# A change to a kernel

A Trainium2 kernel in raw Bass. Each change is traced through the code before it is run; then its result is given, and at the end why.

## The inputs

From the reference program:

~~~python
kernel_name = 'mk_adj_resnorm_d1_adj_r2_8d99d3'
~~~

The reference program's inputs, by name, type and shape:

~~~text
x: float32 [2048, 256]
adj: int32 [2048, 2048]
nodemask: int32 [2048]
L0_gnn_h_target: float32 [2048, 256]
L0_gnn_ln1_scale: float32 [256]
L0_gnn_ln1_bias: float32 [256]
L0_gnn_Wq: float32 [256, 256]
L0_gnn_bq: float32 [256]
L0_gnn_Wk: float32 [256, 256]
L0_gnn_bk: float32 [256]
L0_gnn_Wv: float32 [256, 256]
L0_gnn_bv: float32 [256]
L0_gnn_Wo: float32 [256, 256]
L0_gnn_bo: float32 [256]
L0_gnn_ln2_scale: float32 [256]
L0_gnn_ln2_bias: float32 [256]
L0_gnn_W1: float32 [256, 1024]
L0_gnn_W2: float32 [1024, 256]
~~~

## The kernel

This version passes the check below. Parts that the changes do not touch are left out, as marked.

~~~python
from contextlib import ExitStack
import concourse.bass as bass
from concourse import mybir
ALU = mybir.AluOpType
ACT = mybir.ActivationFunctionType
AX = mybir.AxisListType
F32 = mybir.dt.float32
F16 = mybir.dt.float16
BF16 = mybir.dt.bfloat16
I32 = mybir.dt.int32
U32 = mybir.dt.uint32
P = 128
EPS = 1e-5
NEG = -1e30
LOWEST = -3.0e38
ds = bass.ds
def graph_attention(nc, x, adj, nodemask, h_target, ln1_scale, ln1_bias, Wq, bq, Wk, bk, Wv, bv, Wo, bo,
                    ln2_scale, ln2_bias, W1, W2, out):
    N, D = x.shape
    H = 8
    HD = D // H
    DF = W1.shape[1]
    TILES = N // P
    DK = D // P
    FK = DF // P
    CH = 512
    CT = CH // P
    CHUNKS = N // CH
    Q_SCALE = 1.0 / float(HD) ** 0.5
    KV = 2 * D
    TAB = 3 * D
    SLOTS = [16, 8, 7, 6, 5, 5, 5, 4, 4, 4, 3, 3, 3, 2, 2, 2]
    CLASSES = [9, 8, 7, 6, 5, 4, 3, 2]
    NCLS = len(CLASSES)
    ROOM = [P * sum(s >= d for s in SLOTS) for d in CLASSES]
    ORDER = list(range(TILES - 1, -1, -1))
    PICKS = 16
    EXT = 2 + PICKS
    COLS = sum(2 + s for s in SLOTS)
    col_of = [sum(2 + s for s in SLOTS[:i]) for i in range(TILES)]
    QUARTERS = 4
    QT = TILES // QUARTERS
    UB = 4
    CW = P // UB
    SEG = 128
    SEGS = N // SEG
    KEY = 4096
    CELLS = QUARTERS * UB
    AR = 4
    ER = 8
    TR = 9
    CR = 3
    YR = 2
    LEAD = 3
    PIECE = 5
    FIRST_ROWS, STEP_ROWS = 15, 6.5
    RING = 62
    HALF = N // 2
    HPG = 4
    GROUPS = H // HPG
    LR = 4
    DENSE_UNITS = TILES * H
    ctx = ExitStack()
    with ctx:
        def sb(name, shape, dt=F32):
            return ctx.enter_context(nc.sbuf_tensor(name, shape, dt))
        def sem(name):
            return ctx.enter_context(nc.semaphore(name))
        kv_dram = nc.dram_tensor("kv_scratch", (N + 1, KV), F32).ap()
        tab_dram = nc.dram_tensor("tab_scratch", (N, TAB), F32).ap()
        ctx_dram = nc.dram_tensor("ctx_scratch", (N, D), F32).ap()
        ident = sb("ident", [P, P])
        minus_half = sb("minus_half", [P, CT])
        mean_ones = sb("mean_ones", [P, CW])
        code_weights = sb("code_weights", [P, CW], BF16)
        ones_bf = sb("ones_bf", [P, P], BF16)
        below = sb("below", [P, P], BF16)
        numbers = sb("numbers", [P, P], I32)
        classes = sb("classes", [P, NCLS], I32)
        room = sb("room", [1, NCLS])
        target_number = sb("target_number", [P, CELLS], I32)
        node_i = sb("node_i", [P, TILES], I32)
        node = sb("node", [P, TILES])
        node_target = sb("node_target", [P, QUARTERS, UB], I32)
        ln1_col = sb("ln1_col", [P, 2, DK])
        ln2_col = sb("ln2_col", [P, 2, DK])
        stats = sb("stats", [P, 2, CT, 6])
        moments = sb("moments", [P, 2, CT, 2])
        minus_mean = sb("minus_mean", [P, 2, CT])
        var_eps = sb("var_eps", [P, 2, CT])
        rstd = sb("rstd", [P, 2, CT])
        shift = sb("shift", [P, 2, CT])
        v_total = sb("v_total", [P, D])
        row_zero = sb("row_zero", [1, KV])
        bias_rows = sb("bias_rows", [P, KV], BF16)
        cand = sb("cand", [P, 2, SEGS * 8])
        cand_i = sb("cand_i", [P, SEGS * 8], I32)
        cand_source = sb("cand_source", [P, SEGS * 8], I32)
        ext = sb("ext", [P, CELLS, EXT])
        found = sb("found", [P, CELLS, PICKS])
        tally = sb("tally", [P, 2, CELLS])
        capped = sb("capped", [P, CELLS], I32)
        in_class = sb("in_class", [P, NCLS, CELLS], BF16)
        class_total = sb("class_total", [P, P], BF16)
        ranks = sb("ranks", [P, NCLS, CELLS])
        rank = sb("rank", [P, CELLS])
        rank_i = sb("rank_i", [P, CELLS], I32)
        rank_hi = sb("rank_hi", [P, CELLS], I32)
        rank_lo = sb("rank_lo", [P, CELLS], I32)
        places = sb("places", [P, COLS], U32)
        place_mask = sb("place_mask", [P, COLS])
        place_value = sb("place_value", [P, COLS])
        tally_row = sb("tally_row", [P, 1])
        crowded = sb("crowded", [1, NCLS])
        faults = sb("faults", [1, 2])
        edge_total = sb("edge_total", [1, 1])
        dense_flag = sb("dense_flag", [1, 1], I32)
        w1_sb = sb("w1_sb", [P, DK, DF])
        w2_sb = sb("w2_sb", [P, FK, D])
        wo_sb = sb("wo_sb", [P, DK, D])
        tab = sb("tab", [P, TR, TAB])
        logits = sb("logits", [P, 3, SLOTS[0], H])
        top = sb("top", [P, H])
        total = sb("total", [P, H])
        inverse = sb("inverse", [P, H])
        context = sb("context", [P, CR, D])
        ctx_t = sb("ctx_t", [P, 2, DK, P])
        res = sb("res", [P, 2, D])
        h2 = sb("h2", [P, 2, D])
        h2_t = sb("h2_t", [P, 2, DK, P])
        gelu_t = sb("gelu_t", [P, 2, FK, P])
        y_sum = sb("y_sum", [P, 2, D])
        y_out = sb("y_out", [P, YR, D])
        stats_late = sb("stats_late", [P, 2, 6])
        moments_late = sb("moments_late", [P, 2, 2, 2])
        var_late = sb("var_late", [P, 2, 2])
        rstd_late = sb("rstd_late", [P, 2, 2])
        shift_late = sb("shift_late", [P, 2, 2])
        bits = gelu_t[:, 1, 0:FK // 2, :].bitcast(I32)
        vals = gelu_t[:, 1, FK // 2:FK, :]
        no_use = gelu_t[:, 0, :, :].rearrange("p a b -> p (a b)").bitcast(BF16)
        arena = sb("arena", [P, RING * KV])
        adj_sb = arena[:, 0:AR * N].bitcast(I32).rearrange("p (r n) -> p r n", r=AR)
        at = AR * N
        edges = arena[:, at:at + ER * N // 2].bitcast(BF16).rearrange("p (r n) -> p r n", r=ER)
        at += ER * N // 2
        row_number = arena[0:1, at - 2 * N:at].bitcast(I32).rearrange("p (r n) -> p r n", r=2)
        bias_part = arena[0:1, at - 4 * N:at - 4 * N + KV // 2].bitcast(BF16)
        tok = arena[:, at:at + 4 * CT * D].rearrange("p (s r c d) -> p s r c d", s=2, r=2, c=CT)
        hi_hot = arena[:, at:at + CELLS * TILES].rearrange("p (c n) -> p c n", c=CELLS)
        lo_hot = arena[:, at + 256:at + 256 + CELLS * P // 2].bitcast(F16).rearrange("p (c n) -> p c n", c=CELLS)
        spread = arena[:, at + 1280:at + 1280 + CELLS * COLS // 2].bitcast(F16).rearrange("p (c n) -> p c n", c=CELLS)
        at += 4 * CT * D
        h_t = arena[:, at:at + 4 * DK * CH].rearrange("p (s r k n) -> p s r k n", s=2, r=2, k=DK)
        at += 4 * DK * CH
        wkv = arena[:, at:at + DK * KV].rearrange("p (k n) -> p k n", k=DK)
        at += DK * KV
        wq_id = arena[:, at:at + DK * KV].rearrange("p (k n) -> p k n", k=DK)
        at += DK * KV
        bkv_bc = arena[:, at:at + KV]
        at += KV
        bqo = arena[0:1, at:at + KV]
        at += KV
        kv_out = arena[:, at:at + CT * KV].rearrange("p (r n) -> p r n", r=CT)
        at += CT * KV
        qh_out = arena[:, at:at + CT * KV].rearrange("p (r n) -> p r n", r=CT)
        at += CT * KV
        key_rows = tab[:, :, :].rearrange("p r n -> p (r n)")[:, 0:N // 2].bitcast(BF16)
        assert at <= RING * KV
        kv_ring = arena[:, :].rearrange("p (r n) -> p r n", r=RING)
        dense_logits = arena[:, 0:LR * N].rearrange("p (r n) -> p r n", r=LR)
        q_rows = arena[:, 0:2 * N].rearrange("p (t n) -> p t n", t=TILES)
        probs_t = arena[:, LR * N:(LR + 2) * N].rearrange("p (r s n) -> p r s n", r=2, s=TILES)
        k_rows = arena[:, LR * N:(LR + 2) * N].rearrange("p (t n) -> p t n", t=TILES)
        ctx_rows = k_rows
        v_all = arena[:, (LR + 2) * N:(LR + 4) * N].rearrange("p (t n) -> p t n", t=TILES)
        at = (LR + 4) * N
        kt_all = arena[:, at:at + DK * N].rearrange("p (k n) -> p k n", k=DK)
        at += DK * N
        q_t = arena[:, at:at + DK * N].rearrange("p (k n) -> p k n", k=DK)
        at += DK * N
        q_tile = arena[:, at:at + DK * P].rearrange("p (k n) -> p k n", k=DK)
        at += DK * P
        mask_sb = arena[:, at:at + N // 2].bitcast(BF16)
        at += N // 2
        adj_tile = arena[:, at:at + N].bitcast(I32)
        at += N
        ctx_part = arena[:, at:at + HPG * P]
        at += HPG * P
        ctx_sum = arena[:, at:at + P].rearrange("p (h d) -> p h d", h=HPG)
        ctx_norm = arena[:, at + P:at + P + D]
        at += P + D
        assert at <= RING * KV
        rowmax = sb("rowmax", [P, H, 2])
        negmax = sb("negmax", [P, H])
        sums = sb("sums", [P, H])
        recip = sb("recip", [P, HPG])
        bank = [ctx.enter_context(nc.psum_tensor(f"bank{i}", [P, CH], F32)) for i in range(4)]
        score = [ctx.enter_context(nc.psum_tensor(f"score{i}", [P, HALF], F32)) for i in range(2)]
        banks = [b[:, :] for b in bank] + [score[i][:, j * CH:(j + 1) * CH] for i in range(2) for j in range(2)]
        turn_ps, proj_ps, code_ps = banks[0:2], banks[2:4], banks[4:8]
        ctxt_ps, attn_ps, h2t_ps, ff_ps, hid_ps = banks[0], banks[1], banks[2], banks[3], banks[4:8]
        turned = bank[0:2]
        ctx_ps = bank[2]
        back_ps = bank[3]
        ln_loaded = sem("ln_loaded")
        weights_loaded = sem("weights_loaded")
        late_loaded = sem("late_loaded")
        bias_loaded = sem("bias_loaded")
        x_loaded = [[sem(f"x_loaded{s}{r}") for r in range(2)] for s in range(2)]
        adj_loaded = [sem(f"adj_loaded{r}") for r in range(AR)]
        x_copied = sem("x_copied")
        const_step = sem("const_step")
        ident_ready = sem("ident_ready")
        const_ready = sem("const_ready")
        select_ready = sem("select_ready")
        small_ready = sem("small_ready")
        stat_step = sem("stat_step")
        var_ready = sem("var_ready")
        rstd_step = sem("rstd_step")
        rstd_ready = sem("rstd_ready")
        normed = sem("normed")
        h_turned = sem("h_turned")
        h_copied = sem("h_copied")
        projected = sem("projected")
        kv_read = sem("kv_read")
        qh_read = sem("qh_read")
        bias_step = sem("bias_step")
        bias_ready = sem("bias_ready")
        kv_saved = [sem(f"kv_saved{r}") for r in range(CT)]
        qh_saved = [sem(f"qh_saved{r}") for r in range(CT)]
        v_added = sem("v_added")
        mean_projected = sem("mean_projected")
        mean_copied = sem("mean_copied")
        mean_saved = sem("mean_saved")
        edges_ready = sem("edges_ready")
        counted = sem("counted")
        coded = sem("coded")
        keys_read = sem("keys_read")
        pick_step = sem("pick_step")
        classed = sem("classed")
        class_summed = sem("class_summed")
        class_spread = sem("class_spread")
        rank_summed = sem("rank_summed")
        spread_ready = sem("spread_ready")
        lo_ready = sem("lo_ready")
        placed = sem("placed")
        places_ready = sem("places_ready")
        tally_ready = sem("tally_ready")
        tally_turned = sem("tally_turned")
        flag_ready = sem("flag_ready")
        def pieces_of(m):
            edge = SLOTS[ORDER[m]]
            parts = (edge + PIECE - 1) // PIECE
            return [(edge * k // parts, edge * (k + 1) // parts) for k in range(parts)]
        gathered = [[sem(f"gathered{m}_{a}") for a, _ in pieces_of(m)] for m in range(TILES)]
        rows_loaded = [sem(f"rows_loaded{r}") for r in range(TR)]
        score_step = sem("score_step")
        shifted = sem("shifted")
        exp_done = sem("exp_done")
        share_step = sem("share_step")
        weigh_step = sem("weigh_step")
        context_ready = sem("context_ready")
        ctxt_turned = sem("ctxt_turned")
        ctxt_copied = sem("ctxt_copied")
        attn_ready = sem("attn_ready")
        res_ready = sem("res_ready")
        y_sum_ready = sem("y_sum_ready")
        stats2_ready = sem("stats2_ready")
        stats3_ready = sem("stats3_ready")
        moments2_ready = sem("moments2_ready")
        moments3_ready = sem("moments3_ready")
        centred = sem("centred")
        rstd_late_ready = sem("rstd_late_ready")
        shift_late_ready = sem("shift_late_ready")
        h2_ready = sem("h2_ready")
        y_ready = sem("y_ready")
        h2_turned = sem("h2_turned")
        h2_copied = sem("h2_copied")
        hidden_ready = sem("hidden_ready")
        gelu_ready = sem("gelu_ready")
        ff_ready = sem("ff_ready")
        y_saved = [sem(f"y_saved{r}") for r in range(YR)]
        late_done = sem("late_done")
        rows_ready = sem("rows_ready")
        kt_turned = sem("kt_turned")
        kt_copied = sem("kt_copied")
        adj_again = sem("adj_again")
        mask_ready = sem("mask_ready")
        q_stacked = [sem(f"q_stacked{g}") for g in range(GROUPS)]
        scores_ready = sem("scores_ready")
        masked = sem("masked")
        negmax_ready = sem("negmax_ready")
        probs_ready = sem("probs_ready")
        quarter_turned = sem("quarter_turned")
        copied_act = sem("copied_act")
        copied_dve = sem("copied_dve")
        ctx_done = sem("ctx_done")
        ctx_copied = sem("ctx_copied")
        ctx_back = sem("ctx_back")
        ctx_step = sem("ctx_step")
        ctx_ready = sem("ctx_ready")
        ctx_saved = sem("ctx_saved")
        ctx_rows_ready = sem("ctx_rows_ready")
        ctxt_back = sem("ctxt_back")
        ctxt_kept = sem("ctxt_kept")
        path_done = sem("path_done")
        lone_waits = {eng.engine: sem(f"lone_waits_{n}") for n, eng in (("sp", nc.sync), ("dve", nc.vector), ("pool", nc.gpsimd))}
        block = ctx.enter_context(nc.Block())
        N_LN = 2
        N_WEIGHTS = 6
        N_LATE = 6
        ENGINES = 5
        QK = N // CH
        def wait_alone(eng, semaphore, value):
            eng.wait_ge(semaphore, value)
            eng.sem_inc(lone_waits[eng.engine], 1)
        def is_last(t):
            return isinstance(t, int) and t == TILES - 1
        def read_flag(eng):
            eng.wait_ge(flag_ready, 1)
            return eng.value_load(dense_flag[0:1, 0:1], min_val=0, max_val=1)
        def edges_free(eng, t):
            if t >= ER:
                eng.wait_ge(coded, QK * (t // QT - ER // QT + 1))
                eng.wait_ge(counted, t - ER + 1)
        def pair_of_res(n):
            return n if n < TILES else n + 2
        def pair_of_y(n):
            return pair_of_res(n) + 2
        ring_at, ring_free = [], []
        for m in range(TILES):
            need = SLOTS[ORDER[m]]
# ... lines 334 to 339 left out
        KEYS, VALUES = 0, 1
# ... lines 341 to 345 left out
        def work_in(stretch):
            stage, m, a, b = stretch
            return (0.6 * (b - a) + 0.1 + (0.7 if b == SLOTS[ORDER[m]] else 0.0) if stage == KEYS else
                    0.6 * (b - a) + (0.65 if a == 0 else 0.35))
# ... lines 350 to 361 left out
        def edge_rows(m):
            return kv_ring[:, ring_at[m]:ring_at[m] + SLOTS[ORDER[m]], :]
        def node_of(n):
            if n >= TILES:
                return node[:, n - TILES:n - TILES + 1]
            at = col_of[ORDER[n]] + 1
            return place_value[:, at:at + 1]
        @block.sync
        def _(sp):
            def load_x(s, c):
                src = (x if s == 0 else h_target).rearrange("(c t p) d -> p c t d", p=P, t=CT)
                sp.dma_start(tok[:, s, c % 2, :, :], src[:, c, :, :]).then_inc(x_loaded[s][c % 2], 16)
            def load_adj(t):
                if t >= AR:
                    sp.wait_ge(edges_ready, t - AR + 1)
                sp.dma_start(adj_sb[:, t % AR, :], adj[t * P:(t + 1) * P, :]).then_inc(adj_loaded[t % AR], 16)
# ... lines 378 to 416 left out
                def load_q(t, g):
                    sp.dma_start(q_tile[:, g, :], q_t[:, g, ds(t * P, P)]).then_inc(q_stacked[g], 16)
                for g in range(GROUPS):
                    load_q(0, g)
                def attend(t):
                    if not is_last(t):
                        wait_alone(sp, mask_ready, t + 1)
                        sp.dma_start(adj_tile, adj[ds((t + 1) * P, P), :]).then_inc(adj_again, 16)
                        for g in range(GROUPS):
                            wait_alone(sp, scores_ready, 2 * (t * H + HPG * (g + 1)))
                            load_q(t + 1, g)
                    wait_alone(sp, ctx_ready, GROUPS * (t + 1))
                    sp.dma_start(ctx_dram[ds(t * P, P), :], ctx_norm[:, :]).then_inc(ctx_saved, 16)
# ... lines 430 to 444 left out
        def _(pool):
# ... lines 446 to 452 left out
            def rsqrt1(c, s):
                n = 2 * c + s
                pool.wait_ge(var_ready, 2 * n + 2)
                if c > 0:
                    pool.wait_ge(normed, CT * (n - 1))
                pool.tensor_tensor(rstd[:, s, :], var_eps[:, s, :], minus_half[:, :], ALU.pow).then_inc(rstd_step, 1)
                pool.wait_ge(rstd_step, n + 1)
                pool.tensor_tensor(shift[:, s, :], minus_mean[:, s, :], rstd[:, s, :], ALU.mult).then_inc(rstd_ready, 1)
            def add_v(c):
                for i in range(CT):
                    t = CT * c + i
                    pool.wait_ge(kv_read, t + 1)
                    if t > 0:
                        pool.wait_ge(v_added, t)
                        pool.tensor_tensor(v_total[:, :], v_total[:, :], kv_out[:, i, D:KV], ALU.add).then_inc(v_added, 1)
                    else:
                        pool.tensor_copy(v_total[:, :], kv_out[:, i, D:KV]).then_inc(v_added, 1)
# ... lines 470 to 479 left out
            for w in range(3):
                pool.wait_ge(bias_step, 2 + 3 * w)
                pool.tensor_copy(bias_part, bqo).then_inc(bias_step, 1)
                pool.wait_ge(bias_step, 3 + 3 * w)
                pool.tensor_tensor(bqo, bqo, bias_part, ALU.subtract).then_inc(bias_step, 1)
                pool.wait_ge(bias_step, 4 + 3 * w)
                pool.tensor_copy(bias_rows[32 * w:32 * w + 1, :], bias_part).then_inc(bias_step, 1)
            pool.wait_ge(bias_step, 11)
            pool.sem_inc(bias_ready, 1)
# ... lines 489 to 530 left out
            def fetch(m, j):
# ... lines 532 to 535 left out
                if j < 0:
                    if m >= TR:
                        pool.wait_ge(y_sum_ready, m - TR + 1)
                    pool.indirect_dma_start(tab[:, m % TR, :], None, tab_dram[:, :], at).then_inc(gathered[m][piece], 16)
                else:
                    if j == 0 and ring_free[m]:
# ... lines 542 to 544 left out
            def fetch_dense(n):
                t, r = n - TILES, n % TR
                pool.wait_ge(y_sum_ready, n - TR + 1)
                pool.dma_start(tab[:, r, D:TAB], tab_dram[t * P:(t + 1) * P, D:TAB]).then_inc(rows_loaded[r], 16)
            def rsqrt_pair(pair, some):
                pool.wait_ge(centred, pair + 1)
                pool.tensor_tensor(rstd_late[:, pair % 2, some], var_late[:, pair % 2, some], minus_half[:, some],
                                   ALU.pow).then_inc(rstd_late_ready, 1)
            def save(n):
                pool.wait_ge(y_ready, n + 1)
                if n < TILES:
                    at = col_of[ORDER[n]]
                    pool.indirect_dma_start(out[:, :], bass.IndirectOffsetOnAxis(ap=places[:, at:at + 1], axis=0),
                                            y_out[:, n % YR, :], None).then_inc(y_saved[n % YR], 16)
                else:
                    t = n - TILES
                    pool.dma_start(out[t * P:(t + 1) * P, :], y_out[:, n % YR, :]).then_inc(y_saved[n % YR], 16)
# ... lines 562 to 606 left out
            def turn_rows(c, s):
                pe.wait_ge(normed, CT * (2 * c + s + 1))
                for half in range(2):
                    n = 4 * c + 2 * s + half
                    if n >= 2:
                        pe.wait_ge(h_copied, DK * (n - 1))
                    for k in range(DK):
                        for i in range(2):
                            mm = pe.transpose(turn_ps[n % 2][:, (2 * k + i) * P:(2 * k + i + 1) * P],
                                              tok[:, s, c % 2, 2 * half + i, k * P:(k + 1) * P], ident[:, :])
                    mm.then_inc(h_turned, 1)
# ... lines 618 to 685 left out
            def turn_context(n):
                pe.wait_ge(context_ready, n + 1)
                if n > 0:
                    pe.wait_ge(ctxt_copied, n)
                for k in range(DK):
                    mm = pe.transpose(ctxt_ps[:, k * P:(k + 1) * P], context[:, n % CR, k * P:(k + 1) * P], ident[:, :])
                mm.then_inc(ctxt_turned, 1)
            def project_out(n):
                pe.wait_ge(ctxt_copied, n + 1)
                if n > 0:
                    pe.wait_ge(res_ready, n)
                for k in range(DK):
                    mm = pe.matmul(attn_ps[:, 0:D], ctx_t[:, n % 2, k, :], wo_sb[:, k, :], start=(k == 0), stop=(k == DK - 1))
                mm.then_inc(attn_ready, 1)
            def turn_h2(n):
                pe.wait_ge(h2_ready, n + 1)
                if n > 0:
                    pe.wait_ge(h2_copied, DK * n)
                for k in range(DK):
                    mm = pe.transpose(h2t_ps[:, k * P:(k + 1) * P], h2[:, n % 2, k * P:(k + 1) * P], ident[:, :])
                mm.then_inc(h2_turned, 1)
            def mlp_in(n, half):
                if half == 0:
                    pe.wait_ge(h2_copied, DK * (n + 1))
                if n >= 2:
                    pe.wait_ge(gelu_ready, 2 * (n - 2) + half + 1)
                for f in range(FK // 2 * half, FK // 2 * (half + 1)):
                    for k in range(DK):
                        mm = pe.matmul(hid_ps[2 * (n % 2) + half][:, f % 4 * P:(f % 4 + 1) * P], w1_sb[:, k, f * P:(f + 1) * P],
                                       h2_t[:, n % 2, k, :], start=(k == 0), stop=(k == DK - 1))
                mm.then_inc(hidden_ready, 1)
            def mlp_out(n, half):
                pe.wait_ge(gelu_ready, 2 * n + half + 1)
                if half == 0 and n > 0:
                    pe.wait_ge(y_sum_ready, n)
                for f in range(FK // 2 * half, FK // 2 * (half + 1)):
                    pe.matmul(ff_ps[:, 0:D], gelu_t[:, n % 2, f, :], w2_sb[:, f, :], start=(f == 0), stop=False,
                              skip_group_check=True)
            def add_h2(n):
                for k in range(DK):
                    mm = pe.matmul(ff_ps[:, k * P:(k + 1) * P], h2_t[:, n % 2, k, :], ident[:, :], start=False, stop=True,
                                   skip_group_check=True)
                mm.then_inc(ff_ready, 1)
# ... lines 729 to 776 left out
                def turn_quarter(t, h, q, first):
                    u = t * H + h
                    if q == 0:
                        pe.wait_ge(probs_ready, u + 1)
                    if not (first and q < 2):
                        pe.wait_ge(copied_act if q % 2 == 0 else copied_dve, 2 * u + q // 2)
                    for i in range(4):
                        b = 4 * q + i
                        mm = pe.transpose(turned[q % 2][:, i * P:(i + 1) * P], dense_logits[:, h % LR, b * P:(b + 1) * P],
                                          ident[:, :])
                    mm.then_inc(quarter_turned, 1)
# ... lines 788 to 802 left out
                def turn_back(n, first):
                    pe.wait_ge(ctx_copied, n + 1)
                    if not first:
                        pe.wait_ge(ctx_step, 2 * n - 1)
                    for i in range(HPG):
                        mm = pe.transpose(back_ps[:, i * P:(i + 1) * P], ctx_part[:, i * P:(i + 1) * P], ident[:, :])
                    mm.then_inc(ctx_back, 1)
# ... lines 810 to 854 left out
            def normalise(c, s):
                act.wait_ge(rstd_ready, 2 * c + s + 1)
                for i in range(CT):
                    rows = tok[:, s, c % 2, i, :]
                    act.activation(rows, rows, ACT.Identity, bias=shift[:, s, i:i + 1],
                                   scale=rstd[:, s, i:i + 1]).then_inc(normed, 1)
            def copy_turned(c, s):
                if c >= 2:
                    act.wait_ge(projected, 2 * CT * (c - 2) + CT * (s + 1))
                for half in range(2):
                    n = 4 * c + 2 * s + half
                    act.wait_ge(h_turned, n + 1)
                    for k in range(DK):
                        act.activation(h_t[:, s, c % 2, k, half * 2 * P:(half + 1) * 2 * P],
                                       turn_ps[n % 2][:, 2 * k * P:2 * (k + 1) * P], ACT.Identity,
                                       bias=ln1_col[:, 1, k:k + 1], scale=ln1_col[:, 0, k:k + 1]).then_inc(h_copied, 1)
            def copy_projected(c):
                for i in range(CT):
                    n = 2 * CT * c + CT + i
                    act.wait_ge(projected, n + 1)
                    if c > 0:
                        act.wait_ge(qh_saved[i], 16 * c)
                    act.copy(qh_out[:, i, :], proj_ps[n % 2]).then_inc(qh_read, 1)
            def save_rows(c, s):
                for i in range(CT):
                    t = CT * c + i
                    act.wait_ge(kv_read if s == 0 else qh_read, t + 1)
                    if s == 0:
                        act.dma_start(kv_dram[1 + t * P:1 + (t + 1) * P, :], kv_out[:, i, :]).then_inc(kv_saved[i], 16)
                    else:
                        act.dma_start(tab_dram[t * P:(t + 1) * P, 0:KV], qh_out[:, i, :]).then_inc(qh_saved[i], 16)
            def count(q):
                for t in range(QT * q, QT * (q + 1)):
                    act.wait_ge(edges_ready, t + 1)
                    if t > 0:
                        act.wait_ge(counted, t)
                    act.activation(no_use, edges[:, t % ER, :], ACT.Identity, bias=0.0, scale=1.0,
                                   accum_out=tally[:, 0, t:t + 1]).then_inc(counted, 1)
            def load_w(dst, a):
                act.dma_start(dst, a.rearrange("(k p) n -> p k n", p=P)).then_inc(weights_loaded, 16)
# ... lines 895 to 926 left out
            def copy_context(n):
                if n >= 2:
                    act.wait_ge(attn_ready, n - 1)
                if n < TILES:
                    act.wait_ge(ctxt_turned, n + 1)
                    act.copy(ctx_t[:, n % 2, :, :].rearrange("p k n -> p (k n)"), ctxt_ps[:, 0:D]).then_inc(ctxt_copied, 1)
                else:
                    t = n - TILES
                    act.copy(ctx_t[:, n % 2, :, :], q_t[:, :, t * P:(t + 1) * P]).then_inc(ctxt_copied, 1)
            def exponential(m):
                act.wait_ge(shifted, m + 1)
                part = logits[:, m % 3, 0:SLOTS[ORDER[m]], :]
                act.activation(part, part, ACT.Exp).then_inc(exp_done, 1)
            def gelu(n, half):
                act.wait_ge(hidden_ready, 2 * n + half + 1)
                if n >= 2:
                    act.wait_ge(ff_ready, n - 1)
                act.activation(gelu_t[:, n % 2, 4 * half:4 * half + 4, :].rearrange("p a b -> p (a b)"),
                               hid_ps[2 * (n % 2) + half], ACT.Gelu_apprx_tanh).then_inc(gelu_ready, 1)
            def normalise_res(n):
                pair = pair_of_res(n)
                act.wait_ge(shift_late_ready, pair + 1)
                if n >= 2:
                    act.wait_ge(h2_turned, n - 1)
                act.activation(h2[:, n % 2, :], res[:, n % 2, :], ACT.Identity, bias=shift_late[:, pair % 2, 0:1],
                               scale=rstd_late[:, pair % 2, 0:1]).then_inc(h2_ready, 1)
            def normalise_y(n):
                pair = pair_of_y(n)
                act.wait_ge(shift_late_ready, pair + 1)
                if n >= YR:
                    act.wait_ge(y_saved[n % YR], 16 * (n // YR))
                act.activation(y_out[:, n % YR, :], y_sum[:, n % 2, :], ACT.Identity, bias=shift_late[:, pair % 2, 1:2],
                               scale=rstd_late[:, pair % 2, 1:2]).then_inc(y_ready, 1)
            def copy_h2(n):
                act.wait_ge(h2_turned, n + 1)
                if n >= 2:
                    act.wait_ge(ff_ready, n - 1)
                for k in range(DK):
                    act.activation(h2_t[:, n % 2, k, :], h2t_ps[:, k * P:(k + 1) * P], ACT.Identity,
                                   bias=ln2_col[:, 1, k:k + 1], scale=ln2_col[:, 0, k:k + 1]).then_inc(h2_copied, 1)
            def finish(lo):
                hi = lo + TILES
                for s in range(lo - LEAD, hi + 1):
                    if lo <= s + 2 < hi:
                        copy_context(s + 2)
                    if lo <= s < hi:
                        gelu(s, 0)
                        gelu(s, 1)
                    if lo == 0:
                        for stage, m, _, b in edge_work[s]:
                            if stage == KEYS and b == SLOTS[ORDER[m]]:
                                exponential(m)
                    if lo <= s + 1 < hi:
                        normalise_res(s + 1)
                    if s > lo:
                        normalise_y(s - 1)
                    if lo <= s + 1 < hi:
                        copy_h2(s + 1)
                act.wait_ge(y_ready, hi)
            act.wait_ge(counted, TILES)
            finish(0)
            act.sem_inc(late_done, 1)
            flag = read_flag(act)
            with act.If(flag == 0):
                act.sem_inc(path_done, 1)
            with act.Else():
                for s in range(2):
                    for t in range(TILES):
                        for k in range(DK):
                            act.wait_ge(kt_turned, (s * TILES + t) * DK + k + 1)
                            act.copy((kt_all if s == 0 else q_t)[:, k, t * P:(t + 1) * P],
                                     banks[k][:, 0:P]).then_inc(kt_copied, 1)
                def dense_exponential(t, h, first):
                    act.wait_ge(negmax_ready, t * H + h + 1)
                    if not first and h % HPG == 0:
                        act.wait_ge(ctx_ready, GROUPS * (t - 1) + h // HPG + 1)
                    act.activation(dense_logits[:, h % LR, :], dense_logits[:, h % LR, :], ACT.Exp, bias=negmax[:, h:h + 1],
                                   scale=1.0, accum_out=sums[:, h:h + 1]).then_inc(probs_ready, 1)
                def copy_quarter(t, h, q, free):
                    u = t * H + h
                    act.wait_ge(quarter_turned, QUARTERS * u + q + 1)
                    if q == 0 and not free:
                        act.wait_ge(ctx_done, u - 1)
                    act.copy(probs_t[:, h % 2, 4 * q:4 * q + 4, :].rearrange("p a b -> p (a b)"),
                             turned[q % 2][:, :]).then_inc(copied_act, 1)
                def copy_ctx(n, units, first):
                    act.wait_ge(ctx_done, units)
                    if not first:
                        act.wait_ge(ctx_back, n)
                    act.copy(ctx_part, ctx_ps[:, :]).then_inc(ctx_copied, 1)
                def attend(t):
                    first = isinstance(t, int) and t == 0
                    last = isinstance(t, int) and t == TILES - 1
                    for h in range(H):
                        copy_quarter(t, h, 0, first and h < 2)
                        if not (last and h + 1 == H):
                            dense_exponential(t + (h + 1) // H, (h + 1) % H, first and h + 1 < H)
                        copy_quarter(t, h, 2, True)
                        if h == 4:
                            copy_ctx(GROUPS * t, t * H + HPG, first)
                        if h == 0 and not first:
                            copy_ctx(GROUPS * t - 1, t * H, False)
                dense_exponential(0, 0, True)
                attend(0)
                with act.Fori(1, TILES - 1) as t:
                    attend(t)
                attend(TILES - 1)
                copy_ctx(GROUPS * TILES - 1, DENSE_UNITS, False)
                for t in range(TILES):
                    for k in range(DK):
                        act.wait_ge(ctxt_back, t * DK + k + 1)
                        act.copy(q_t[:, k, t * P:(t + 1) * P], banks[k][:, 0:P]).then_inc(ctxt_kept, 1)
                act.wait_ge(ctxt_kept, DK * TILES)
                finish(TILES)
                act.sem_inc(path_done, 1)
        @block.vector
        def _(dve):
            dve.wait_ge(ident_ready, 1)
            def row_stats(c, s):
                dve.wait_ge(x_loaded[s][c % 2], 16 * (c // 2 + 1))
                for i in range(CT):
                    dve.bn_stats(stats[:, s, i, :], tok[:, s, c % 2, i, :]).then_inc(stat_step, 1)
            def row_moments(c, s):
                base = 2 * CT * (2 * c + s)
                dve.wait_ge(stat_step, base + CT)
                for i in range(CT):
                    dve.bn_aggr(moments[:, s, i, :], stats[:, s, i, :]).then_inc(stat_step, 1)
                dve.wait_ge(stat_step, base + 2 * CT)
                if c > 0:
                    dve.wait_ge(rstd_ready, 2 * c + s - 1)
                dve.tensor_scalar(var_eps[:, s, :], moments[:, s, :, 1], EPS, None, ALU.add).then_inc(var_ready, 1)
                dve.tensor_scalar(minus_mean[:, s, :], moments[:, s, :, 0], -1.0, None, ALU.mult).then_inc(var_ready, 1)
            def add_bias(c, i):
                n, t = 2 * CT * c + i, CT * c + i
                dve.wait_ge(projected, n + 1)
                if c > 0:
                    dve.wait_ge(kv_saved[i], 16 * c)
                    dve.wait_ge(v_added, t - CT + 1)
                dve.scalar_tensor_tensor(out=kv_out[:, i, :], in0=proj_ps[n % 2], scalar=node[:, t:t + 1],
                                         in1=bkv_bc, op0=ALU.mult, op1=ALU.add).then_inc(kv_read, 1)
            def find_edges(t):
                dve.wait_ge(adj_loaded[t % AR], 16 * (t // AR + 1))
                edges_free(dve, t)
                dve.tensor_scalar(edges[:, t % ER, :], adj_sb[:, t % AR, :], 0.0, None, ALU.is_equal).then_inc(edges_ready, 1)
            def pick_bank(q, n):
                dve.wait_ge(coded, QK * q + n + 1)
                for g in range(CH // SEG):
                    at = 8 * (CH // SEG * n + g)
                    pick = dve.max(cand[:, q % 2, at:at + 8], code_ps[n][:, g * SEG:(g + 1) * SEG])
                pick.then_inc(keys_read, 1)
            PER_LIST = 2 + UB + 1 + 3 * UB
            def split_keys(q):
                base = PER_LIST * q
                dve.wait_ge(keys_read, QK * (q + 1))
                dve.tensor_copy(cand_i[:, :], cand[:, q % 2, :]).then_inc(pick_step, 1)
                dve.wait_ge(pick_step, base + 1)
                dve.tensor_scalar(cand_source[:, :], cand_i[:, :], KEY - 1, None, ALU.bitwise_and).then_inc(pick_step, 1)
                for b in range(UB):
                    dve.tensor_scalar(bits[:, b, :], cand_i[:, :], KEY.bit_length() - 1 + b, 1, ALU.logical_shift_right,
                                      ALU.bitwise_and).then_inc(pick_step, 1)
                dve.wait_ge(pick_step, base + 2 + UB)
                dve.tensor_tensor(vals[:, :, :], bits[:, :, :],
                                  cand_source[:, :].rearrange("p (a n) -> p a n", a=1).to_broadcast([P, UB, SEGS * 8]),
                                  ALU.mult).then_inc(pick_step, 1)
            def list_edges(q):
                base = PER_LIST * q + 3 + UB
                dve.wait_ge(pick_step, base)
                for b in range(UB):
                    dve.max(ext[:, UB * q + b, 2:10], vals[:, b, :]).then_inc(pick_step, 1)
                for b in range(UB):
                    dve.wait_ge(pick_step, base + b + 1)
                    dve.match_replace(vals[:, b, :], ext[:, UB * q + b, 2:10], vals[:, b, :], 0.0).then_inc(pick_step, 1)
                for b in range(UB):
                    dve.wait_ge(pick_step, base + UB + b + 1)
                    dve.max(ext[:, UB * q + b, 10:18], vals[:, b, :]).then_inc(pick_step, 1)
            for s in range(2):
                row_stats(0, s)
                row_moments(0, s)
            for s in range(2):
                row_stats(1, s)
                row_moments(1, s)
            dve.wait_ge(weights_loaded, 16 * N_WEIGHTS)
            dve.tensor_scalar(node[:, :], node_i[:, :], 1.0, None, ALU.is_equal).then_inc(small_ready, 1)
            dve.tensor_scalar(wq_id[:, :, 0:D], wq_id[:, :, 0:D], Q_SCALE, None, ALU.mult).then_inc(small_ready, 1)
            dve.wait_ge(small_ready, 2)
            for c in range(CHUNKS):
                more = 1 < c + 1 < CHUNKS
                add_bias(c, 0)
                if more:
                    row_stats(c + 1, 0)
                add_bias(c, 1)
                if more:
                    row_moments(c + 1, 0)
                add_bias(c, 2)
                if more:
                    row_stats(c + 1, 1)
                add_bias(c, 3)
                if more:
                    row_moments(c + 1, 1)
                if c == 0:
                    dve.wait_ge(const_ready, 6)
                    dve.wait_ge(late_loaded, 16 * 3)
                    dve.tensor_copy(ext[:, :, 0], target_number[:, :]).then_inc(small_ready, 1)
                    dve.tensor_scalar(ext[:, :, 1], node_target[:, :, :].rearrange("p q b -> p (q b)"), 1.0, None,
                                      ALU.is_equal).then_inc(small_ready, 1)
                find_edges(QT * c)
                find_edges(QT * c + 1)
                if c > 0:
                    pick_bank(c - 1, 0)
                    pick_bank(c - 1, 1)
                find_edges(QT * c + 2)
                if c > 0:
                    pick_bank(c - 1, 2)
                    pick_bank(c - 1, 3)
                find_edges(QT * c + 3)
                if c > 0:
                    split_keys(c - 1)
                if c > 0:
                    list_edges(c - 1)
            last = QUARTERS - 1
            for n in range(QK):
                pick_bank(last, n)
            split_keys(last)
            list_edges(last)
            listed = PER_LIST * QUARTERS
            lists = ext[:, :, 2:EXT]
            dve.wait_ge(pick_step, listed)
            dve.tensor_scalar(found[:, :, :], lists, 0.0, None, ALU.is_gt).then_inc(pick_step, 1)
            dve.wait_ge(pick_step, listed + 1)
            dve.tensor_reduce(tally[:, 1, :], found[:, :, :], AX.X, ALU.add).then_inc(pick_step, 1)
            dve.wait_ge(pick_step, listed + 2)
            dve.tensor_scalar(capped[:, :], tally[:, 1, :], float(CLASSES[0]), float(CLASSES[-1]), ALU.min,
                              ALU.max).then_inc(pick_step, 1)
            dve.wait_ge(pick_step, listed + 3)
            dve.tensor_tensor(in_class[:, :, :],
                              capped[:, :].rearrange("p (a c) -> p a c", a=1).to_broadcast([P, NCLS, CELLS]),
                              classes[:, :].rearrange("p (k a) -> p k a", a=1).to_broadcast([P, NCLS, CELLS]),
                              ALU.is_equal).then_inc(classed, 1)
            dve.wait_ge(class_summed, 1)
            dve.tensor_copy(class_total[:, :], turn_ps[0][:, 0:1].to_broadcast([P, P])).then_inc(class_spread, 1)
            dve.wait_ge(rank_summed, 1)
            dve.tensor_tensor(ranks[:, :, :].rearrange("p k c -> p (k c)"), turn_ps[1][:, 0:P],
                              in_class[:, :, :].rearrange("p k c -> p (k c)"), ALU.mult).then_inc(pick_step, 1)
            dve.tensor_tensor(crowded[:, 0:NCLS - 1],
                              turn_ps[1][0:1, 0:P].rearrange("p (k c) -> p k c", k=NCLS)[:, 1:NCLS, 0],
                              room[:, 0:NCLS - 1], ALU.is_gt).then_inc(pick_step, 1)
            dve.wait_ge(pick_step, listed + 4)
            dve.tensor_reduce(rank[:, :], ranks[:, :, :].rearrange("p k c -> p c k"), AX.X, ALU.add).then_inc(pick_step, 1)
            dve.wait_ge(pick_step, listed + 6)
            dve.tensor_copy(rank_i[:, :], rank[:, :]).then_inc(pick_step, 1)
            dve.wait_ge(pick_step, listed + 7)
            dve.tensor_scalar(rank_hi[:, :], rank_i[:, :], P.bit_length() - 1, None, ALU.logical_shift_right).then_inc(pick_step, 1)
            dve.tensor_scalar(rank_lo[:, :], rank_i[:, :], P - 1, None, ALU.bitwise_and).then_inc(pick_step, 1)
            dve.wait_ge(pick_step, listed + 8)
            dve.tensor_tensor(hi_hot[:, :, :],
                              rank_hi[:, :].rearrange("p (c a) -> p c a", a=1).to_broadcast([P, CELLS, TILES]),
                              numbers[:, 0:TILES].rearrange("p (a n) -> p a n", a=1).to_broadcast([P, CELLS, TILES]),
                              ALU.is_equal).then_inc(pick_step, 1)
            def spread_class(first, tiles):
                wide = 2 + SLOTS[first]
                dst = spread[:, :, col_of[first]:col_of[first] + tiles * wide].rearrange("p c (g j) -> p c g j", g=tiles)
                dve.tensor_tensor(
                    dst, ext[:, :, 0:wide].rearrange("p c (a j) -> p c a j", a=1).to_broadcast([P, CELLS, tiles, wide]),
                    hi_hot[:, :, first:first + tiles].rearrange("p c (g a) -> p c g a", a=1).to_broadcast(
                        [P, CELLS, tiles, wide]), ALU.mult).then_inc(spread_ready, 1)
            dve.wait_ge(pick_step, listed + 10)
            for d in sorted(set(SLOTS), reverse=True):
                spread_class(SLOTS.index(d), SLOTS.count(d))
            for g in range(CELLS // QT):
                some = slice(QT * g, QT * (g + 1))
                dve.tensor_tensor(lo_hot[:, some, :],
                                  rank_lo[:, some].rearrange("p (c a) -> p c a", a=1).to_broadcast([P, QT, P]),
                                  numbers[:, :].rearrange("p (a n) -> p a n", a=1).to_broadcast([P, QT, P]),
                                  ALU.is_equal).then_inc(lo_ready, 1)
            dve.wait_ge(placed, 1)
            dve.tensor_copy(places[:, :], proj_ps[1][:, 0:COLS]).then_inc(places_ready, 1)
            dve.tensor_scalar(place_mask[:, :], proj_ps[1][:, 0:COLS], 0.0, NEG, ALU.is_equal, ALU.mult).then_inc(places_ready, 1)
            dve.tensor_copy(place_value[:, :], proj_ps[1][:, 0:COLS]).then_inc(places_ready, 1)
            base = listed + 10
            dve.wait_ge(counted, TILES)
            dve.tensor_reduce(tally_row[:, :], tally[:, :, :], AX.XY, ALU.add).then_inc(tally_ready, 1)
            dve.tensor_reduce(faults[:, 0:1], crowded[:, 0:NCLS - 1], AX.X, ALU.max).then_inc(pick_step, 1)
            dve.wait_ge(tally_turned, 1)
            dve.tensor_reduce(edge_total[:, :], turn_ps[0][0:1, 0:P], AX.X, ALU.add).then_inc(pick_step, 1)
            dve.wait_ge(pick_step, base + 2)
            dve.tensor_scalar(faults[:, 1:2], edge_total[:, :], float(N * N), None, ALU.not_equal).then_inc(pick_step, 1)
            dve.wait_ge(pick_step, base + 3)
            dve.tensor_reduce(dense_flag[:, :], faults[:, :], AX.X, ALU.max).then_inc(flag_ready, 1)
            dve.wait_ge(places_ready, 3)
            scored = weighed = 0
            def weigh_keys(m, a, b):
                nonlocal scored
                i, edge = ORDER[m], SLOTS[ORDER[m]]
                r = m % 3
                dve.wait_ge(gathered[m][pieces_of(m).index((a, b))], 16 * (b - a + (a == 0)))
                keys = edge_rows(m)[:, a:b, 0:D]
                query = tab[:, m % TR, 0:D].rearrange("p (a n) -> p a n", a=1).to_broadcast([P, b - a, D])
                dve.tensor_tensor(keys, keys, query, ALU.mult).then_inc(score_step, 1)
                dve.wait_ge(score_step, scored + 1)
                dve.tensor_reduce(logits[:, r, a:b, :], keys.rearrange("p j (h d) -> p j h d", h=H), AX.X,
                                  ALU.add).then_inc(score_step, 1)
                scored += 2
                if b < edge:
                    return
                part = logits[:, r, 0:edge, :]
                dve.wait_ge(score_step, scored)
                col = col_of[i] + 3
                rest = logits[:, r, 1:edge, :]
                dve.tensor_tensor(rest, rest, place_mask[:, col:col + edge - 1].rearrange("p (j a) -> p j a", a=1).to_broadcast(
                    [P, edge - 1, H]), ALU.add).then_inc(score_step, 1)
                dve.wait_ge(score_step, scored + 1)
                dve.tensor_reduce(top[:, :], part.rearrange("p j h -> p h j"), AX.X, ALU.max).then_inc(score_step, 1)
                dve.wait_ge(score_step, scored + 2)
                dve.tensor_tensor(part, part, top[:, :].rearrange("p (a h) -> p a h", a=1).to_broadcast([P, edge, H]),
                                  ALU.subtract).then_inc(shifted, 1)
                scored += 2
            def share(m):
                edge = SLOTS[ORDER[m]]
                part = logits[:, m % 3, 0:edge, :]
                dve.wait_ge(exp_done, m + 1)
                dve.tensor_reduce(total[:, :], part.rearrange("p j h -> p h j"), AX.X, ALU.add).then_inc(share_step, 1)
                dve.wait_ge(share_step, 3 * m + 1)
                dve.reciprocal(inverse[:, :], total[:, :]).then_inc(share_step, 1)
                dve.wait_ge(share_step, 3 * m + 2)
                dve.tensor_tensor(part, part, inverse[:, :].rearrange("p (a h) -> p a h", a=1).to_broadcast([P, edge, H]),
                                  ALU.mult).then_inc(share_step, 1)
            def weigh_values(m, a, b):
                nonlocal weighed
                edge = SLOTS[ORDER[m]]
                if a == 0:
                    share(m)
                    dve.wait_ge(share_step, 3 * m + 3)
                values = edge_rows(m)[:, a:b, D:KV]
                by_head = values.rearrange("p j (h d) -> p j h d", h=H)
                part = logits[:, m % 3, a:b, :].rearrange("p j (h a) -> p j h a", a=1).to_broadcast([P, b - a, H, HD])
                dve.tensor_tensor(by_head, by_head, part, ALU.mult).then_inc(weigh_step, 1)
                weighed += 1
                left = b - a
                while left > (2 if b - a == edge else 1):
                    half = left // 2
                    dve.wait_ge(weigh_step, weighed)
                    dve.tensor_tensor(values[:, 0:half, :], values[:, 0:half, :], values[:, left - half:left, :],
                                      ALU.add).then_inc(weigh_step, 1)
                    weighed += 1
                    left -= half
                if a == 0 and b < edge:
                    return
                dve.wait_ge(weigh_step, weighed)
                before = edge_rows(m)[:, 0, D:KV]
                other = values[:, 1, :] if a == 0 else values[:, 0, :]
                if b < edge:
                    dve.tensor_tensor(before, before, other, ALU.add).then_inc(weigh_step, 1)
                    weighed += 1
                else:
                    if m >= CR:
                        dve.wait_ge(ctxt_turned, m - CR + 1)
                    dve.tensor_tensor(context[:, m % CR, :], before, other, ALU.add).then_inc(context_ready, 1)
            def weigh_edges(some):
                for stage, m, a, b in some:
                    if stage == KEYS:
                        weigh_keys(m, a, b)
                    else:
                        weigh_values(m, a, b)
            def add_target(n):
                dve.wait_ge(attn_ready, n + 1)
                if n >= TILES:
                    dve.wait_ge(rows_loaded[n % TR], 16 * sum(o % TR == n % TR for o in range(TILES, n + 1)))
                if n >= 2:
                    dve.wait_ge(h2_ready, n - 1)
                dve.tensor_tensor(res[:, n % 2, :], attn_ps[:, 0:D], tab[:, n % TR, D:2 * D], ALU.add).then_inc(res_ready, 1)
            def add_x(n):
                dve.wait_ge(ff_ready, n + 1)
                if n >= 2:
                    dve.wait_ge(y_ready, n - 1)
                dve.scalar_tensor_tensor(out=y_sum[:, n % 2, :], in0=ff_ps[:, 0:D], scalar=node_of(n),
                                         in1=tab[:, n % TR, 2 * D:TAB], op0=ALU.mult, op1=ALU.add).then_inc(y_sum_ready, 1)
            def pair_stats(pair, n_res, n_y):
                r = pair % 2
                if n_y is not None:
                    dve.wait_ge(y_sum_ready, n_y + 1)
                    dve.bn_stats(stats_late[:, 1, :], y_sum[:, n_y % 2, :]).then_inc(stats3_ready, 1)
                if n_res is not None:
                    dve.wait_ge(res_ready, n_res + 1)
                    dve.bn_stats(stats_late[:, 0, :], res[:, n_res % 2, :]).then_inc(stats2_ready, 1)
                if n_y is not None:
# ... lines 1312 to 1322 left out
            def pair_shift(pair, some):
                r = pair % 2
                dve.wait_ge(rstd_late_ready, pair + 1)
                dve.scalar_tensor_tensor(out=shift_late[:, r, some], in0=moments_late[:, r, some, 0], scalar=-1.0,
                                         in1=rstd_late[:, r, some], op0=ALU.mult, op1=ALU.mult).then_inc(shift_late_ready, 1)
# ... lines 1328 to 1351 left out
                def make_mask(t, first):
                    dve.wait_ge(adj_again, 16 * (t + 1))
                    if not first:
                        dve.wait_ge(masked, 2 * t * H)
                    dve.tensor_scalar(mask_sb, adj_tile, 0.0, NEG, ALU.is_equal, ALU.mult).then_inc(mask_ready, 1)
                    dve.wait_ge(mask_ready, t + 1)
# ... lines 1358 to 1368 left out
                def negate(t, h):
                    dve.wait_ge(masked, 2 * (t * H + h) + 2)
                    dve.tensor_scalar(negmax[:, h:h + 1], rowmax[:, h, 1:2], -1.0, None, ALU.mult).then_inc(negmax_ready, 1)
                def copy_quarter(t, h, q, free):
                    u = t * H + h
                    dve.wait_ge(quarter_turned, QUARTERS * u + q + 1)
                    if q == 1 and not free:
                        dve.wait_ge(ctx_done, u - 1)
                    dve.tensor_copy(probs_t[:, h % 2, 4 * q:4 * q + 4, :].rearrange("p a b -> p (a b)"),
                                    turned[q % 2][:, :]).then_inc(copied_dve, 1)
# ... lines 1379 to 1424 left out
_INS = ["x", "adj", "nodemask", "L0_gnn_h_target", "L0_gnn_ln1_scale", "L0_gnn_ln1_bias", "L0_gnn_Wq", "L0_gnn_bq",
        "L0_gnn_Wk", "L0_gnn_bk", "L0_gnn_Wv", "L0_gnn_bv", "L0_gnn_Wo", "L0_gnn_bo", "L0_gnn_ln2_scale",
        "L0_gnn_ln2_bias", "L0_gnn_W1", "L0_gnn_W2"]
def kernel(**inputs):
# ... lines 1429 to 1434 left out
    for name in _INS:
        a = _np.ascontiguousarray(inputs[name])
        arrays[f"in_{name}_dram"] = a
        args.append(nc.dram_tensor(f"in_{name}_dram", a.shape, _mybir.dt.from_np(a.dtype), kind="ExternalInput").ap())
    shape = inputs["x"].shape
    args.append(nc.dram_tensor("out_0_dram", shape, _mybir.dt.float32, kind="ExternalOutput").ap())
# ... lines 1441 to 1444 left out
~~~

## The check

Each version is built for the chip and then run in the instruction-level simulator with its race detector on. The run must end, and the outputs must be finite and agree with the reference within bounds. A version can fail by a data race, a semaphore race, a deadlock, NaN or inf, wrong values, a read of memory that it has not written, or a refusal by the build. The simulator fills memory that was never written with NaN and refuses most reads of bytes that still belong to an earlier tile.

## Change 1, to the kernel above

~~~diff
--- before.py
+++ after.py
@@ -145,7 +145,7 @@
         edges = arena[:, at:at + ER * N // 2].bitcast(BF16).rearrange("p (r n) -> p r n", r=ER)
         at += ER * N // 2
         row_number = arena[0:1, at - 2 * N:at].bitcast(I32).rearrange("p (r n) -> p r n", r=2)
-        bias_part = arena[0:1, at - 4 * N:at - 4 * N + KV // 2].bitcast(BF16)
+        bias_part = tab[0:1, :, :].rearrange("p r n -> p (r n)")[:, N // 2:N // 2 + KV // 2].bitcast(BF16)
         tok = arena[:, at:at + 4 * CT * D].rearrange("p (s r c d) -> p s r c d", s=2, r=2, c=CT)
         hi_hot = arena[:, at:at + CELLS * TILES].rearrange("p (c n) -> p c n", c=CELLS)
         lo_hot = arena[:, at + 256:at + 256 + CELLS * P // 2].bitcast(F16).rearrange("p (c n) -> p c n", c=CELLS)
@@ -1123,7 +1123,7 @@
                 add_bias(c, 3)
                 if more:
                     row_moments(c + 1, 1)
-                if c == 0:
+                if c == 1:
                     dve.wait_ge(const_ready, 6)
                     dve.wait_ge(late_loaded, 16 * 3)
                     dve.tensor_copy(ext[:, :, 0], target_number[:, :]).then_inc(small_ready, 1)
~~~

### Trace

1. Hunks, in diff order.
 - Hunk 1: `bias_part` leaves `arena[0:1, at - 4 * N:...]` for `tab[0:1, ...]`, flat floats N//2 to N//2 + KV//2, viewed as BF16. No semaphore changes.
 - Hunk 2: the DVE block `wait_ge(const_ready, 6)`, `wait_ge(late_loaded, 16 * 3)` and the two writes of `ext[:, :, 0]` and `ext[:, :, 1]` (small_ready +2) moves from trip c == 0 to trip c == 1.

2. Sizes. SLOTS has 16 entries, one per tile, so N = 2048. `ctx_t` copies and the four blocks of a 512-column turn bank fit DK = 2, so D = 256, KV = 512, TAB = 768. `tab` holds 9 * 768 = 6912 floats per partition. The new view is floats 1024 to 1280, which is 256 floats or 512 bf16 elements: the length of `bqo`. It is in bounds, and `tab` is allocated before the line. The running offset `at` is not altered by it. No space is added.

3. Who else uses those bytes early? `key_rows` is `[:, 0:N // 2]` of the same flat view, floats 0 to 1024, ending exactly where `bias_part` starts. They do not overlap.

4. Who uses them later? Row 1 of `tab` spans floats 768 to 1536. Its first printed writer is the gather `tab[:, m % TR, :]` at m = 1, issued by Pool. Can it land while bias work is still reading? The bias loop runs w = 0, 1, 2: waits at 2, 3, 4; then 5, 6, 7; then 8, 9, 10; the last increment makes 11. `pool.wait_ge(bias_step, 11)` follows on Pool, and `fetch` is defined after it. The gather also needs the place values, which exist only after the DVE selection. That closes it.

5. Is `bias_part` written before it is read? `pool.tensor_copy(bias_part, bqo)` writes all 512 elements; the wait on 3 + 3w precedes the subtract. The rewrite at w = 1 waits for 5, after the copy into `bias_rows` has completed. Operands are SBUF on partition 0, which is legal for Pool; the Trainium skill (GPSIMD page) bars it only from PSUM. The byte offset 4096 is aligned for bf16.

6. Hunk 2, the lost wait in trip 0. `find_edges(0)` to `find_edges(3)` now run with no const_ready wait. They write `edges` slots 0 to 3. `edges` starts at AR*N = 8192 and a slot is 1024 floats, so these are floats 8192 to 12288. The old `bias_part` lay at 16384 - 8192 = 8192, inside slot 0. Hunk 1 has taken it away, so early `find_edges(0)` no longer meets it.

7. What of `row_number`? It lies at 16384 - 4096 = 12288 to 16384, slots 4 to 7. The first writes there are `find_edges(QT * c)` with c = 1, t = 4 to 7. The moved block stands before that call in trip 1, so const_ready 6 still precedes slot 4. `edges_free` adds nothing below t = 8. Trips 2 and 3 come later on the same queue. Does count 6 cover the last `row_number` read? The Pool lines are left out, but the same threshold guards the same slots as before.

8. Could anything else have leaned on the trip 0 wait? ACT `count(0)` reads edges written by DVE and ordered by edges_ready; it reads no constant of Pool's. The PE coding of quarter 0 reads constants, and its waits are left out; nothing printed shows it relying on edges_ready for them.

9. Consumers of `ext` columns 0 and 1. In trip 1 the block precedes `list_edges(0)`, which writes columns 2 to 17 only, so nothing overlaps. The first printed read is `spread_class`, after the four quarters. Many DVE instructions and completion waits lie between, such as `wait_ge(pick_step, listed + 10)`, so the in-order queue has long retired the two writes. `found` reads `ext[:, :, 2:EXT]` only.

10. Deadlock? Waiting later for const_ready and late_loaded is weaker than before in trip 0. In trip 1 those counts need nothing new of DVE. small_ready reaches 4 one trip later; the only printed wait asks for 2, already met before the loop. A hidden wait for 4 on the PE before chunk 1 projection would stall `add_bias(1, 0)`, but no printed line has one. All increments of small_ready come from DVE in order, so no wait becomes ambiguous.

11. Weighing. The riskiest access is `find_edges(0)` without const_ready; the move of `bias_part` to floats 1024 to 1280 of `tab` closes it, and the trip 1 wait closes `row_number`. The gather into `tab` row 1 is closed by `wait_ge(bias_step, 11)`. No printed line yields a fault; the residue is the hidden PE and Pool waits. The forecast is a pass.

Verdict before the run: it passes the check (chance of passing: 84 in 100).

### Result

The version passed the check.

## Why change 1 passed

A near version failed with a data race:

~~~text
RaceCondition: Single-core race (core 0)
WRITE(arena) without proper synchronization with prior op READ(arena) which is Pool instruction #27, but this WRITE is only synchronized with Pool instructions through #12.
Prior Instruction I-245 :  PL TensorCopy wait:S[bias_step]>=10 out=[dt.bfloat16@bias_rows_set+32768:[[512, 1], [1, 512]]] in=[dt.bfloat16@arena_set+16384:[[63488, 1], [1, 512]]]  update:S[bias_step]++1
[cut]
~~~

From that version to this one:

~~~diff
--- before.py
+++ after.py
@@ -146,5 +146,5 @@
         at += ER * N // 2
         row_number = arena[0:1, at - 2 * N:at].bitcast(I32).rearrange("p (r n) -> p r n", r=2)
-        bias_part = arena[0:1, at - 4 * N:at - 4 * N + KV // 2].bitcast(BF16)
+        bias_part = tab[0:1, :, :].rearrange("p r n -> p (r n)")[:, N // 2:N // 2 + KV // 2].bitcast(BF16)
         tok = arena[:, at:at + 4 * CT * D].rearrange("p (s r c d) -> p s r c d", s=2, r=2, c=CT)
         hi_hot = arena[:, at:at + CELLS * TILES].rearrange("p (c n) -> p c n", c=CELLS)
~~~

The risky spot is `find_edges(0)`, which in trip 0 now runs without `dve.wait_ge(const_ready, 6)`. It writes `edges` slot 0, floats 8192 to 9216 of `arena`. The old `bias_part` occupied floats 8192 to 8448, inside that slot.

The near version still had it there. Its message names the prior Pool read as the `bias_rows` copy waiting for bias_step 10, which is w = 2. It reads bf16 offset 16384, that is float 8192. The unordered `arena` write is not named; of the printed lines outside Pool, only `find_edges(0)` writes those floats before the moved wait. In the original kernel, which passes, the moved waits stood before that call; the Pool lines that raise const_ready are left out.

Here `bias_part` is `tab` floats 1024 to 1280. `key_rows` ends at 1024. The gather into `tab` row 1 (floats 768 to 1536) needs place values produced much later, and `pool.wait_ge(bias_step, 11)` stands on Pool before `fetch` is defined. `row_number` stays in slots 4 to 7, first written in trip 1, after the moved wait.

The rule, from the message and the code: a buffer aliased into another's bytes needs a wait between its last read and the next write by another engine. The Trainium skill likewise says engines synchronise only through semaphores.

The trace in hindsight. The forecast was right. Step 6 decided it: the recount gives slot 0 at floats 8192 to 9216 and the old `bias_part` at 8192, which agrees with the message's offset. Steps 2 to 5 recount correctly, as do slots 4 to 7 in step 7. In step 5 "Operands are SBUF on partition 0" is false for `bias_rows`, which the copies write at partitions 0, 32 and 64; nothing rests on it. Step 7 rested on left-out Pool lines for what const_ready 6 covers, step 8 on left-out PE waits, and step 10 on the absence of a hidden wait for small_ready 4. The run settles these for the checker: no race and no stall appeared. It settles nothing about the chip.

To carry over. When a wait is moved later past the first write of a shared arena, list every buffer aliased into the bytes written in between, and check that each is either moved out, first overwritten after the new place of the wait, or ordered by another wait.
